# A change to a kernel

A Trainium2 kernel in raw Bass. Each change is traced through the code before it is run; then its result is given, and at the end why.

## The inputs

From the reference program:

~~~python
kernel_name = 'mk_gnn_preln_d4_gnn_r32_7e534f'
~~~

The reference program's inputs, by name, type and shape:

~~~text
x: float32 [3125, 128]
src: int32 [50000]
dst: int32 [50000]
edge_attr_32: float32 [50000, 32]
edge_attr_64: float32 [50000, 64]
edge_type_5: int32 [50000]
node_type_3: int32 [3125]
L0_gnn_We: float32 [3, 64, 128]
L0_gnn_be: float32 [3, 128]
L0_gnn_W1: float32 [3, 128, 128]
L0_gnn_b1: float32 [3, 128]
L0_gnn_W2: float32 [3, 128, 128]
L0_gnn_b2: float32 [3, 128]
L0_gnn_gamma: float32 [3, 128]
L0_gnn_beta: float32 [3, 128]
L1_gnn_WQ: float32 [5, 128, 128]
L1_gnn_WK: float32 [5, 128, 128]
L1_gnn_WV: float32 [5, 128, 128]
L1_gnn_a_vec: float32 [256]
L2_gnn_W_Q: float32 [3, 8, 16, 16]
L2_gnn_W_K: float32 [3, 8, 16, 16]
L2_gnn_W_V: float32 [3, 8, 16, 16]
L2_gnn_W_edge: float32 [5, 8, 16, 16]
L2_gnn_mu: float32 [8, 5]
L2_gnn_W_out: float32 [128, 128]
L2_gnn_b_out: float32 [128]
L2_gnn_ln1_g: float32 [128]
L2_gnn_ln1_b: float32 [128]
L2_gnn_W1: float32 [128, 512]
L2_gnn_b1: float32 [512]
L2_gnn_W2: float32 [512, 128]
L2_gnn_b2: float32 [128]
L2_gnn_ln2_g: float32 [128]
L2_gnn_ln2_b: float32 [128]
L3_gnn_W1: float32 [128, 288]
L3_gnn_b1: float32 [128]
L3_gnn_W2: float32 [128, 128]
L3_gnn_b2: float32 [128]
L3_gnn_Wu: float32 [128, 128]
L3_gnn_bu: float32 [128]
L3_gnn_gamma: float32 [128]
L3_gnn_beta: float32 [128]
~~~

## The kernel

This version passes the check below. Parts that the changes do not touch are left out, as marked.

~~~python
from contextlib import ExitStack
import numpy as np
import concourse.bass as bass
from concourse import mybir
F32 = mybir.dt.float32
I32 = mybir.dt.int32
BF16 = mybir.dt.bfloat16
U8 = mybir.dt.uint8
ALU = mybir.AluOpType
ACT = mybir.ActivationFunctionType
DVE, PE = mybir.EngineType.DVE, mybir.EngineType.PE
AX = mybir.AxisListType.X
P = 128
N, E, D = 3125, 50000, 128
NBLK = (N + P - 1) // P
NPAD = NBLK * P
LASTROWS = N - (NBLK - 1) * P
EA, EB = 64, 32
NREL, NTYPE, NHEAD = 5, 3, 8
HD = D // NHEAD
# ... lines 21 to 32 left out
NG = NPAD // G
NG4 = 4
GT = NT // NG4
NCODE = NBLK * NREL
T1W = D + 4
EAB = EA + EB
W2N = D + NHEAD
# ... lines 40 to 42 left out
def build(nc, a, out):
    ctx = ExitStack()
    with ctx:
# ... lines 46 to 53 left out
        tab0 = dram("table_gine", [NPAD, D])
        tab1 = dram("table_rel", [NPAD * NREL, D])
        slotrow = dram("slot_rows", [2, NT, P], BF16)
        vals = dram("slot_values", [NB, P, B * D])
        resets = dram("reset_rows", [NT, NHEAD, P])
        tab2 = dram("table_keys_values", [NPAD * NREL, 2 * D])
        tab3 = dram("table_msg", [NPAD, D])
# ... lines 61 to 69 left out
        score = sb("score", [P, NT * NHEAD])
        X = sb("X", [P, NBLK, D])
        HA = sb("HA", [P, NBLK * (D + W2N)])
        H, AG = HA[:, 0:NPAD].rearrange("p (b d) -> p b d", b=NBLK), HA[:, NPAD:NBLK * (D + W2N)]
        MX = sb("MX", [P, NBLK, NHEAD])
        last = sb("last", [P, NBLK], I32)
        iota_b = sb("iota_b", [P, P], BF16)
# ... lines 77 to 79 left out
        KP = sb("KP", [P, 3, NCODE], BF16)
# ... lines 81 to 83 left out
        arena = sb("arena", [P, 5 * NPAD])
# ... lines 85 to 95 left out
        rz = sb("rz", [B * NHEAD, 4, P])
        sf = sb("sf", [B * NHEAD, 2, P])
# ... lines 98 to 104 left out
        ps = ctx.enter_context(nc.psum_tensor("ps", [P, 8, 512], F32))
        aren = arena[:, :]
        T = [aren[:, i * NPAD:(i + 1) * NPAD] for i in range(5)]
# ... lines 108 to 201 left out
        def run(eng, stages, of=0):
            deep = max(lag for lag, _ in stages)
# ... lines 204 to 225 left out
        def blocks_of(eng, which, t):
            _, values = nc.values_load_multi_w_load_instructions(
# ... lines 228 to 230 left out
        class Sems:
            def __init__(self, p, *names, gath=False, ea=False):
                self.of = {n: sem(f"{p}_{n}") for n in names}
# ... lines 234 to 275 left out
        XL = AG[:, 0:NPAD].rearrange("p (b d) -> p b d", b=NBLK)
# ... lines 277 to 285 left out
        relw = aren[:, NPAD:NPAD + 2 * NREL * D]
# ... lines 287 to 304 left out
        relsum = psf[:, 0:NPAD].rearrange("p (b d) -> p b d", b=NBLK)
# ... lines 306 to 312 left out
        muv = small[:, 0, 0:NHEAD * NREL]
        flat_ring, flat_msg = (v[:, :, :, :].rearrange("p a b d -> p (a b d)") for v in (ring, msg))
        QB = [v[:, 0:NPAD // 2].bitcast(BF16).rearrange("p (b d) -> p b d", b=NBLK) for v in (flat_ring, flat_msg, AG)]
# ... lines 316 to 319 left out
        kvring = aren[:, NPAD:NPAD + 4 * B * 2 * D].rearrange("p (s j w) -> p s j w", s=4, j=B)
        MXP = T[3][:, 0:NBLK * 3 * NHEAD // 2].bitcast(BF16).rearrange("p (b i g) -> p b i g", b=NBLK, i=3)
        mx_rest = T[3][:, 2 * NPAD // 4:2 * NPAD // 4 + NBLK * NHEAD].rearrange("p (b g) -> p b g", b=NBLK)
        densum = psf[:, NPAD:NPAD + NBLK * NHEAD].rearrange("p (b g) -> p b g", b=NBLK)
# ... lines 324 to 329 left out
        def _(sp):
# ... lines 331 to 371 left out
            for l in range(3):
# ... lines 373 to 394 left out
                if l == 1:
# ... lines 396 to 399 left out
                    for g in range(NG4):
                        sp.dma_start(resets[g * GT:(g + 1) * GT], RSD[:, g, :].unsqueeze(1).to_broadcast([GT, NHEAD, P])).then_inc(rowsd_out, 16)
# ... lines 402 to 425 left out
            for h in range(NHEAD):
# ... lines 427 to 431 left out
            for h in range(NHEAD):
                s = slice(h * HD, (h + 1) * HD)
                load(WEb[s, :, s], a["L2_gnn_W_edge"][:, h].rearrange("t d f -> d t f"))
            load(muv, a["L2_gnn_mu"].rearrange("h r -> (h r)").rearrange("(a c) -> a c", a=1).to_broadcast([P, NHEAD * NREL]))
# ... lines 436 to 514 left out
        def _(pool):
# ... lines 516 to 579 left out
        def _(dve):
# ... lines 581 to 586 left out
            def norm(src, dst, relu=False, gb=False):
                for _ in norm_parts(src, dst, relu, gb):
# ... lines 589 to 622 left out
            ch(V.tensor_copy(iota_b[:, :], idx5[:, 0:P]))
# ... lines 624 to 692 left out
            for _ in other:
# ... lines 694 to 708 left out
            def onehots(made, used, buf, count=lambda t: t.n):
                def body(t):
                    for _ in range(3):
# ... lines 712 to 825 left out
            split([KP[:, i, :] for i in range(3)], ps[:, 4, 0:NCODE], rest[:, 0:NCODE])
# ... lines 827 to 875 left out
            def segment_onehots(t):
                if t.late(4):
                    dve.wait_ge(qs2["sums"], t.n - 3)
                tt(ohb[:, t.s4], iota_b[:, :].unsqueeze(1).to_broadcast([P, B, P]),
# ... lines 880 to 902 left out
            for b0 in range(0, NBLK, 5):
                _, at = nc.values_load_multi_w_load_instructions(
# ... lines 905 to 965 left out
            def scan_max(t):
# ... lines 967 to 970 left out
                V.tensor_tensor_scan(sf[:, t.h, :], rz[:, t.s4, :], ps[0:B * NHEAD, 4 + t.h, 0:P], 0.0, ALU.add, ALU.max).then_inc(qm["scanned"], 1)
# ... lines 972 to 1004 left out
            ch(V.memset(gm[:, :, :, NHEAD:NHEAD + 1], 1.0))
# ... lines 1006 to 1019 left out
            for b in range(NBLK):
                for part, r0, nr in ((0, 0, 4), (1, 4, 1)):
# ... lines 1022 to 1024 left out
                    for r in range(r0, r0 + nr):
                        ins = tt(kwb[:, b % 2, r, :].rearrange("p (h d) -> p h d", h=NHEAD),
                                 ps[:, 4 + 2 * (b % 2) + part, (r - r0) * D:(r - r0 + 1) * D].rearrange("p (h d) -> p h d", h=NHEAD),
                                 muv.rearrange("p (h r) -> p h r", h=NHEAD)[:, :, r:r + 1].to_broadcast([P, NHEAD, HD]), ALU.mult)
# ... lines 1029 to 1032 left out
            def tr_score(t):
                ch_tr.start(t.k)
                s = small3[:, t.s4, 0:B * NHEAD]
# ... lines 1036 to 1046 left out
                ch_tr.step(V.tensor_scalar(score[:, bass.ds(t.k * (B * NHEAD), B * NHEAD)], s, 0.0, None, ALU.add))
                yield
                ch_tr.done()
            run(dve, [(9, acc_max(NHEAD)), (3, tr_score), (5, scan_max), (6, end_onehots), (1, max_dst_onehots)])
# ... lines 1051 to 1060 left out
            def tr_logit(t):
# ... lines 1062 to 1065 left out
                own = small4[:, t.s4, 0:B * NHEAD]
                ch_tl.step(V.reduce_sum(own.rearrange("p (j g) -> p j g", j=B),
                                        ps[:, 7, 0:B * 3 * NHEAD].rearrange("p (j i g) -> p j g i", j=B, i=3), AX))
# ... lines 1069 to 1071 left out
                ch_tl.step(tt(small3[:, t.s4, 0:B * NHEAD], score[:, bass.ds(t.k * (B * NHEAD), B * NHEAD)], own, ALU.subtract))
# ... lines 1073 to 1075 left out
            def tr_message(t):
                dve.wait_ge(qt["exp"], t.n + 1)
                dve.wait_ge(values_in[t.s4], t.u * 16 + 16)
                tt(msg[:, t.s4, :, 0:D].rearrange("p j (g d) -> p j g d", g=NHEAD),
                   ring[:, t.s4, :, 0:D].rearrange("p j (g d) -> p j g d", g=NHEAD),
                   msg[:, t.s4, :, D:W2N].unsqueeze(3).to_broadcast([P, B, NHEAD, HD]), ALU.mult).then_inc(qt["messages"], 1)
# ... lines 1082 to 1084 left out
            rden = T[4][:, 0:NBLK * NHEAD].rearrange("p (b g) -> p b g", b=NBLK)
            ch(V.tensor_scalar(rden, den, 1e-10, None, ALU.add))
            ch(V.reciprocal(rden, rden))
            for g in range(NHEAD):
# ... lines 1089 to 1127 left out
        def _(act):
# ... lines 1129 to 1265 left out
            def picked(t):
# ... lines 1267 to 1269 left out
                A.activation(gm[:, t.s4, :, 0:NHEAD], ps[:, t.h, 0:B * NHEAD].rearrange("p (j g) -> p j g", j=B), ACT.Copy).then_inc(qm["picked"], 1)
# ... lines 1271 to 1277 left out
            def tr_exp(t):
# ... lines 1279 to 1281 left out
                A.activation(msg[:, t.s4, :, D:W2N], small3[:, t.s4, 0:B * NHEAD].rearrange("p (j g) -> p j g", j=B), ACT.Exp).then_inc(qt["exp"], 1)
# ... lines 1283 to 1299 left out
            hid = [T[2], T[3], T[4], AG[:, 0:NPAD]]
# ... lines 1301 to 1333 left out
        def _(pe):
# ... lines 1335 to 1406 left out
                pe.wait_ge(dve_made, slot_fields)
                for w, v in enumerate((KE, dl[:, :], S_)):
                    for g in range(NG4):
                        ins = M.transpose(ps[0:GT, 4 + w, g * P:(g + 1) * P], v[:, g * GT:(g + 1) * GT], ident[:, :])
                ins.then_inc(pe_made, 1)
                pe.wait_ge(dve_made, ends_set)
                for g in range(NG4):
                    M.transpose(ps[:, 7, g * GT:(g + 1) * GT], NEK[:, g, 1:P + 1], ident[0:GT, 0:GT])
                    ins = M.transpose(ps[:, 4, g * GT:(g + 1) * GT], NED[:, g, 1:P + 1], ident[0:GT, 0:GT])
                ins.then_inc(pe_made, 1)
            for l in range(3):
                join.to(f"weights{l}")
                if l == 1:
                    turn_rows()
                if l == 0:
                    run(pe, [(9, seg_gine), (6, edge_terms), (2, moved), (0, keys_spread)], l)
                else:
                    run(pe, [(2, seg_gine), (0, edge_terms)], l)
                join.to(f"gine{l}")
                turn_all(XL)
                join.to(f"sumT{l}")
                product((wt[:, D:2 * D], T[1]))
                join.to(f"hiddenT{l}")
                product((wt[:, 2 * D:3 * D], T[2]))
                join.to(f"outT{l}")
                turned_back(T[3])
            join.to("rel_weights")
            turn_all(H)
            join.to("rel_T")
            for r in range(2 * NREL):
                c = 0 if r < NREL else 1
                ins = M.matmul(ps[:, 4, r:r + 1], relw[:, r * D:(r + 1) * D], col[:, c:c + 1], start=True, stop=True)
            ins.then_inc(relv_ps, 1)
            join.to("rel_vectors")
            kq = ps[:, 4, 0:2 * NCODE].rearrange("p (c b r) -> p c b r", c=2, b=NBLK)
            for b in range(NBLK):
                ins = M.matmul(kq[:, :, b, :], T[0][:, b * P:(b + 1) * P], wt[:, NREL * D:NREL * D + 2 * NREL], start=True, stop=True)
            ins.then_inc(pe_made, 1)
            for b in range(NBLK):
                s = 2 * (b % 2)
                hb = T[0][:, b * P:(b + 1) * P]
                if b >= 2:
                    pe.wait_ge(rows_rdy, b - 1)
                M.matmul(ps[:, s, :], hb, wt[:, 0:512], start=True, stop=True)
                M.matmul(ps[:, s + 1, 0:D], hb, wt[:, 512:NREL * D], start=True, stop=True).then_inc(vt_ps, 1)
            pe.wait_ge(dve_made, kq_set)
            def lookups(t):
                pe.wait_ge(ql["onehotT"], t.n + 1)
                if t.late(2):
                    pe.wait_ge(ql["picked"], t.n * B - B)
                    pe.wait_ge(ql["q_copied"], t.n - 1)
                blocks = blocks_of(pe, PE, t)
                for j in range(B):
                    by_src, by_dst = (oT[:, t.h, w, j * P:(j + 1) * P] for w in range(2))
                    for i in range(3):
                        M.matmul(ps[:, 5 + t.h, j * NCODE:(j + 1) * NCODE], by_src, KP[:, i, :], start=(i == 0), stop=(i == 2))
                    ins = M.matmul(ps[:, 4 + 3 * t.h, j * 3 * NREL:(j + 1) * 3 * NREL], by_dst,
                                   QP[:, bass.ds(blocks[j], 1), :, :].rearrange("p a i r -> p (a i r)"), start=True, stop=True)
                ins.then_inc(ql["node"], 1)
            run(pe, [(2, lookups)])
            pe.wait_ge(dve_made, sc_set)
            for g in range(NG4):
                ins = M.transpose(ps[0:GT, 0, g * P:(g + 1) * P], S_[:, g * GT:(g + 1) * GT], ident[:, :])
            ins.then_inc(pe_made, 1)
            pe.wait_ge(dve_made, seg_set)
            for w, v in enumerate((FR[:, 1:513], DR)):
                for g in range(NG4):
                    ins = M.transpose(ps[:, 1 + w, g * GT:(g + 1) * GT], v[:, g * P:(g + 1) * P], ident[0:GT, 0:GT])
            ins.then_inc(pe_made, 1)
            pe.wait_ge(dve_made, gm_set)
            def segment_sums(t):
                pe.wait_ge(qs2["onehot"], t.n + 1)
                if t.late(2):
                    pe.wait_ge(qs2["copied"], t.n - 1)
                for j in range(B):
                    o = 9 * NREL * j
                    ins = M.matmul(ps[:, 3 + t.h, o:o + 9 * NREL], ohb[:, t.s4, j, :],
                                   GM[:, bass.ds(t.k * B + j, 1), :, :].rearrange("p a i c -> p (a i c)"), start=True, stop=True)
                ins.then_inc(qs2["sums"], 1)
            run(pe, [(1, segment_sums)])
            pe.wait_ge(qs2["copied"], NB)
            any_row = X[0:1, 0:4, :].rearrange("p b d -> p (b d)")
            for z in range(7):
# ... lines 1490 to 1495 stand in the diff
                    pe.wait_ge(qa["picked"], t.n)
                blocks = blocks_of(pe, PE, t)
                for j in range(B):
                    ins = M.matmul(ps[:, 7, j * 6 * NREL:(j + 1) * 6 * NREL], oT[:, t.h, 0, j * P:(j + 1) * P],
                                   MRP[:, bass.ds(blocks[j], 1), :, :, :].rearrange("p a c i r -> p (a c i r)"), start=True, stop=True)
                ins.then_inc(qa["node"], 1)
            def att_sums(t):
                pe.wait_ge(qa["onehot"], t.n + 1)
                pe.wait_ge(rel_in[t.s4], t.u * 16 + 16)
                blocks = blocks_of(pe, PE, t)
                for j in range(B):
# ... lines 1507 to 1512 stand in the diff
                ins = M.matmul(ps[:, z, 0:n], b2row[0:1, :], any_row[:, 0:n], start=False, stop=True)
            ins.then_inc(pe_made, 1)
            join.to("rel_out")
            def turn_onehot(q, count, made="onehot", buf=oh):
                def body(t):
                    pe.wait_ge(q[made] if made else onehot_tr, count(t) + 1)
                    if t.has(2):
                        pe.wait_ge(q["onehotT"], count(t) - 1)
                    for j in range(B):
                        ins = M.transpose(ps[:, t.h, j * P:(j + 1) * P], buf[:, t.s4 % buf.shape[1], j, :], ident[:, :])
                    ins.then_inc(q["turned"], 1)
                return body
            def turn_scores(t):
                pe.wait_ge(qm["scores"], t.n + 1)
                if t.late(2):
                    pe.wait_ge(qm["scanned"], t.n - 1)
                M.transpose(ps[0:B * NHEAD, 4 + t.h, 0:P], small3[:, t.s4, 0:B * NHEAD], ident[:, :]).then_inc(qm["rows"], 1)
            def turn_maxima(t):
                pe.wait_ge(qm["scanned"], t.n + 1)
                if t.late(2):
                    pe.wait_ge(qm["picked"], t.n - 1)
                pe.sem_inc(pe_go, 1)
                M.transpose(ps[:, t.h, 0:B * NHEAD], sf[:, t.h, :], ident[0:B * NHEAD, 0:B * NHEAD]).then_inc(qm["back"], 1)
            def max_lookups(t):
                pe.wait_ge(qm["onehotT"], t.n + 1)
                if t.late(2):
                    pe.wait_ge(qm["scores"], t.n - 1)
                blocks = blocks_of(pe, PE, t)
                for j in range(B):
                    for i in range(3):
                        ins = M.matmul(ps[:, 2 + t.h, j * P:(j + 1) * P], oT[:, t.h, 0, j * P:(j + 1) * P],
                                       QB[i][:, bass.ds(blocks[j], 1), :].rearrange("p a d -> p (a d)"), start=(i == 0), stop=(i == 2))
                ins.then_inc(qm["node"], 1)
            def max_sums(t):
                pe.wait_ge(qm["onehot"], t.n + 1)
                pe.wait_ge(qm["picked"], t.n + 1)
                if t.late(2):
                    pe.wait_ge(qm["ch_acc"], t.n * 2 - 2)
                for j in range(B):
                    ins = M.matmul(ps[:, 6 + t.h, 9 * j:9 * j + 9], oh[:, t.s4, j, :], gm[:, t.s4, j, 0:9], start=True, stop=True)
                ins.then_inc(qm["sums"], 1)
            def node_rows(q, rhs, out_of, count, free):
                def body(t):
                    pe.wait_ge(q["onehotT"], count(t) + 1)
                    if t.has(2):
                        pe.wait_ge(q[free], t.n - 1)
                    blocks = blocks_of(pe, PE, t)
                    for j in range(B):
                        ins = M.matmul(out_of(t, j), ohT[:, t.h, j, :], rhs(blocks[j]), start=True, stop=True)
                    ins.then_inc(q["node"], 1)
                return body
            def rows_at(v, w):
                return lambda b: v[:, bass.ds(b, 1), 0:w].rearrange("p a w -> p (a w)")
            own = lambda t: t.n
            def pair(w):
                return lambda t, j: ps[:, 4 + 2 * t.h + j // 2, (j % 2) * 256:(j % 2) * 256 + w]
            join.to("tr_masked")
            turn_all(T3[3])
            turn_all(T3[4])
            turn_all(XL)
            join.to("tr_T")
            product(*[(WKb[:, t, :], T[t]) for t in range(NTYPE)])
            join.to("tr_keysT")
            for b in range(NBLK):
                s = group()
                for t in range(NTYPE):
                    ins = M.matmul(ps[:, s, 0:2 * D], T[t][:, b * P:(b + 1) * P], WQV[:, t, :], start=(t == 0), stop=(t == NTYPE - 1))
                ins.then_inc(pn_full, 1)
            join.to("tr_qv")
            for b in range(NBLK):
                kb, s = T[3][:, b * P:(b + 1) * P], 4 + 2 * (b % 2)
                if b >= 2:
                    pe.wait_ge(vals_rdy, 2 * (b - 1))
                M.matmul(ps[:, s, :], kb, WE[:, 0:512], start=True, stop=True).then_inc(kw_ps, 1)
                M.matmul(ps[:, s + 1, 0:D], kb, WE[:, 512:NREL * D], start=True, stop=True).then_inc(kw_ps, 1)
            join.to("tr_values")
            run(pe, [(8, max_sums), (2, max_lookups), (4, turn_scores), (6, turn_maxima)])
            join.to("tr_zero")
            for z in range(7):
                n = min(512, NPAD + NBLK * NHEAD - z * 512)
                M.matmul(ps[:, z, 0:n], b2row[0:1, :], wt[0:1, 0:n], start=True, stop=False)
            def tr_lookups(t):
                pe.wait_ge(qt["onehotT"], t.n + 1)
                if t.late(1):
                    pe.wait_ge(qt["picked"], t.n)
                blocks = blocks_of(pe, PE, t)
                for j in range(B):
                    ins = M.matmul(ps[:, 7, j * 3 * NHEAD:(j + 1) * 3 * NHEAD], oT[:, t.h, 0, j * P:(j + 1) * P],
                                   MXP[:, bass.ds(blocks[j], 1), :, :].rearrange("p a i g -> p (a i g)"), start=True, stop=True)
                ins.then_inc(qt["node"], 1)
            def tr_into(t):
                pe.wait_ge(qt["onehot"], t.n + 1)
                pe.wait_ge(qt["messages"], t.n + 1)
                pe.sem_inc(pe_go, 1)
                blocks = blocks_of(pe, PE, t)
                for j in range(B):
                    M.matmul(psf[:, bass.ds(blocks[j] * D, D)], oh[:, t.s4, j, :], msg[:, t.s4, j, 0:D], start=False, stop=False)
# ... lines 1610 to 1615 stand in the diff
                ins = M.matmul(ps[:, z, 0:n], b2row[0:1, :], wt[0:1, 0:n], start=False, stop=True)
            ins.then_inc(pe_made, 1)
            join.to("tr_mean")
            turn_all(T3[0])
            join.to("tr_meanT")
            product((wt[:, 0:D], T[1]))
            join.to("tr_mixT")
            turned_back(T[2])
            join.to("tr_norm1")
            turn_all(T3[0])
            join.to("tr_norm1T")
            for c in range(4):
                product((wt[:, D + c * D:D + (c + 1) * D], T[1]))
            join.to("tr_hiddenT")
            hid = [T[2], T[3], T[4], AG[:, 0:NPAD]]
            product(*[(wt[:, D + FF + c * D:D + FF + (c + 1) * D], hid[c]) for c in range(4)])
            join.to("tr_ffT")
            turned_back(T[1])
            join.to("mp_weights")
            turn_all(H)
            join.to("mp_T")
            for g in range((NBLK + 3) // 4):
                s, n = group(), min(4, NBLK - 4 * g)
                for j in range(n):
                    hb = T[0][:, (4 * g + j) * P:(4 * g + j + 1) * P]
                    ins = M.matmul(ps[:, s, j * P:(j + 1) * P], hb, wt[:, D:2 * D], start=True, stop=True)
                ins.then_inc(pn_full, 1)
                if g >= 2:
                    pe.wait_ge(nt_free, g - 1)
                for j in range(n):
                    hb = T[0][:, (4 * g + j) * P:(4 * g + j + 1) * P]
                    ins = M.matmul(ps[:, 4 + g % 2, j * P:(j + 1) * P], hb, wt[:, 2 * D:3 * D], start=True, stop=True)
                ins.then_inc(nt_ps, 1)
            join.to("mp_table")
            def nd_mp(t):
                pe.wait_ge(qp["onehotT"], t.n + 1)
                pe.wait_ge(qp.ea[t.h], t.i * 16 + 16)
                if t.late(2):
                    pe.wait_ge(qp["added"], t.n - 1)
                blocks = blocks_of(pe, PE, t)
                for j in range(B):
                    o = ps[:, 2 + t.h, j * P:(j + 1) * P]
                    M.matmul(o, ear[:, t.h, j * P:(j + 1) * P], wt[:, 0:D], start=True, stop=False)
                    ins = M.matmul(o, ohT[:, t.h, j, :], rows_at(T3[2], D)(blocks[j]), start=False, stop=True)
                ins.then_inc(qp["node"], 1)
            run(pe, [(3, sums(qp, D + 1, pair(D + 1))), (1, nd_mp), (0, turn_onehot(qp, own))])
            join.to("mp")
            turn(lambda b: agg3[:, b, 0:D])
            turn(lambda b: agg3[:, b, D:D + 1], cols=1)
            join.to("mp_sumT")
            product((wt[:, 3 * D:4 * D], T[3]), (b2row[0:1, :], T[4][0:1]))
            join.to("mp_msgT")
            product((wt[:, 4 * D:5 * D], T[0]))
            join.to("mp_updT")
            turned_back(T[1])
            join.to("mp_out")
_INS = ["x", "src", "dst", "edge_attr_32", "edge_attr_64", "edge_type_5", "node_type_3",
        "L0_gnn_We", "L0_gnn_be", "L0_gnn_W1", "L0_gnn_b1", "L0_gnn_W2", "L0_gnn_b2", "L0_gnn_gamma", "L0_gnn_beta",
        "L1_gnn_WV", "L1_gnn_a_vec",
        "L2_gnn_W_Q", "L2_gnn_W_K", "L2_gnn_W_V", "L2_gnn_W_edge", "L2_gnn_mu", "L2_gnn_W_out", "L2_gnn_b_out",
        "L2_gnn_ln1_g", "L2_gnn_ln1_b", "L2_gnn_W1", "L2_gnn_b1", "L2_gnn_W2", "L2_gnn_b2", "L2_gnn_ln2_g", "L2_gnn_ln2_b",
        "L3_gnn_b1", "L3_gnn_b2", "L3_gnn_bu", "L3_gnn_gamma", "L3_gnn_beta"]
_TURNED = {"WKT": ("L1_gnn_WK", (0, 2, 1)), "WQT": ("L1_gnn_WQ", (0, 2, 1)), "W3T": ("L3_gnn_W1", (1, 0)),
           "W32T": ("L3_gnn_W2", (1, 0)), "WuT": ("L3_gnn_Wu", (1, 0))}
def kernel(**inputs):
    import concourse.bacc as _bacc
    from concourse.bass_utils import run_bass_kernel_spmd as _run
    nc = _bacc.Bacc("TRN2", target_bir_lowering=False, num_devices=1)
    arrays, args = {}, {}
    laid = {name: inputs[name] for name in _INS}
    laid.update({name: np.transpose(inputs[of], axes) for name, (of, axes) in _TURNED.items()})
    for name, v in laid.items():
        v = np.ascontiguousarray(v)
        arrays[f"in_{name}"] = v
        args[name] = nc.dram_tensor(f"in_{name}", v.shape, mybir.dt.from_np(v.dtype), kind="ExternalInput").ap()
    out = nc.dram_tensor("out_x", (N, D), F32, kind="ExternalOutput").ap()
    build(nc, args, out)
    r = _run(nc, [arrays], core_ids=[0])
    return r.results[0]["out_x"]
~~~

## The check

Each version is built for the chip and then run in the instruction-level simulator with its race detector on. The run must end, and the outputs must be finite and agree with the reference within bounds. A version can fail by a data race, a semaphore race, a deadlock, NaN or inf, wrong values, a read of memory that it has not written, or a refusal by the build. The simulator fills memory that was never written with NaN and refuses most reads of bytes that still belong to an earlier tile.

## Change 1, to the kernel above

~~~diff
--- before.py
+++ after.py
@@ -1490,6 +1490,9 @@
                 n = min(512, NPAD - z * 512)
                 M.matmul(ps[:, z, 0:n], b2row[0:1, :], any_row[:, 0:n], start=True, stop=False)
             pe.wait_ge(dve_made, mr_set)
+            def keep_busy(n):
+                for _ in range(n):
+                    M.matmul(ps[:, 7, 120:495], iota_b[:, :], KP[:, :, :].rearrange("p i c -> p (i c)"), start=True, stop=True)
             def att_lookups(t):
                 pe.wait_ge(qa["onehotT"], t.n + 1)
                 if t.late(1):
@@ -1507,6 +1510,8 @@
                     ins = M.matmul(psf[:, bass.ds(blocks[j] * D, D)], oh[:, t.s4, j, :],
                                    ring[:, t.s4, j, 0:D], start=False, stop=False)
                 ins.then_inc(qa["sums"], 1)
+                keep_busy(4)
+            keep_busy(14)
             run(pe, [(6, att_sums), (2, att_lookups)])
             for z in range(7):
                 n = min(512, NPAD - z * 512)
@@ -1610,6 +1615,8 @@
                     ins = M.matmul(psf[:, bass.ds(blocks[j] * NHEAD + NPAD, NHEAD)], oh[:, t.s4, j, :], msg[:, t.s4, j, D:W2N],
                                    start=False, stop=False)
                 ins.then_inc(qt["sums"], 1)
+                keep_busy(3)
+            keep_busy(14)
             run(pe, [(5, tr_into), (2, tr_lookups)])
             for z in range(7):
                 n = min(512, NPAD + NBLK * NHEAD - z * 512)
~~~

### Trace

1. Hunks.
 - Hunk 1 defines `keep_busy(n)`: n matmuls into `ps[:, 7, 120:495]`, stationary `iota_b`, moving `KP`, no wait and no increment.
 - Hunk 2 adds `keep_busy(4)` at the end of `att_sums` and `keep_busy(14)` before that loop.
 - Hunk 3 adds `keep_busy(3)` at the end of `tr_into` and `keep_busy(14)` before that loop.
 - No semaphore count or allocation changes.

2. Shapes. NBLK = 25, NCODE = 125, so `KP` flattens to 375 columns and 120:495 is 375 wide. 375 fp32 is 1500 bytes inside one 2 KiB bank. `iota_b` is [128,128] BF16, as is `KP`. Both operands are in SBUF and the output is in PSUM, so the instruction is legal.

3. Are the operands written? `iota_b` is filled by `V.tensor_copy(iota_b[:, :], idx5[:, 0:P])`, and `KP` by `split([KP[:, i, :] for i in range(3)], ...)`. PE already read `KP` in `lookups`, after `kq_set`. Both are their own `sb` tensors, not arena views. No printed line rewrites them later, so this is not a read of unwritten memory.

4. Does `start=True` damage a sum? The Trainium skill's PSUM page says it clears the written bits of the whole bank on the quadrants written. The open sums are `psf[:, 0:3200]` (banks 0 to 6, bank 6 up to column 128), and the denominators reach 3400, still bank 6. Bank 7 holds only lookup results, each a single matmul with `start=True, stop=True`. B is 4 (the 96 columns of `j*3*NHEAD`, with `rz` of B*NHEAD rows), so lookups use 0:120 in the first loop and 0:96 in the second. No byte overlap and no lost partial sum.

5. Initial fillers. In the first loop `pe.wait_ge(dve_made, mr_set)` stands before the 14. In the second, `join.to("tr_zero")` stands before the zeroing and the 14. Earlier bank 7 readers belong to phases behind those waits, although the join bodies are left out. These are less suspicious than the loop fillers.

6. Who reads bank 7 inside the loop? In the second loop `tr_logit` does, with `V.reduce_sum(..., ps[:, 7, 0:B * 3 * NHEAD]...)` on VectorE. The original protects it with `if t.late(1): pe.wait_ge(qt["picked"], t.n)` ahead of the next lookup. The new fillers carry no such wait.

7. Trips of `run(pe, [(5, tr_into), (2, tr_lookups)])`, taking the stages of a trip in list order.
 - Trip 2: lookups(0). Trips 3 and 4: lookups(1), lookups(2), each waiting for the preceding picked.
 - Trip 5: tr_into(0) waits `qt["onehot"]` ≥ 1 and `qt["messages"]` ≥ 1, does its sums, then three fillers write bank 7. Lookup 2 was finished on trip 4 and incremented `qt["node"]`; its reader `tr_logit(2)` may be running. The wait picked ≥ 3 comes only afterwards, in lookups(3).
 - Middle trip 100: fillers follow tr_into(95), while lookup 97's result is open to VectorE. The waits give messages ≥ 96, not picked ≥ 98.
 - The last drain trips have no new lookup, but the trip right after the final lookup has the same exposure.

8. Does messages(n) imply picked(n+2)? Only if VectorE issues message n after logit n+2. `tr_message` itself waits for `qt["exp"]` ≥ n+1, which concerns its own tile. VectorE's lags for this run are left out. The printed lists put the deeper stage first here; under that form message n precedes logit n+2 in one trip, leaving the read unordered. No printed line closes the question.

9. First loop: `run(pe, [(6, att_sums), (2, att_lookups)])`. On trip 6 att_sums(0) waits `qa["onehot"]` ≥ 1 and `rel_in`, then runs four fillers. Lookup 3 was issued on trip 5, and its reader signals picked = 4, which PE awaits only in lookups(4), after the fillers. `onehot` ≥ 1 would have to imply picked ≥ 4, a distance of three tiles. The body on VectorE is left out, and no printed wait provides that.

10. Do disjoint columns save it? The Trainium skill's PSUM page says a TensorE write and a VectorE or ScalarE access in the same bank and quadrant collide even at disjoint columns, and that the guard must be by bank. Both accesses span all 128 partitions, so all four quadrants are shared. Columns 120:495 avoid byte overlap only.

11. Deadlock and semaphores: the fillers neither wait nor increment, so counts are unchanged. At the tail, the later matmuls that increment `pe_made` complete after the fillers, since matmuls complete in program order.

12. Weighing. Values, operands and counts hold. The remaining fault is a filler write into bank 7 while the lookup's reader is still on that bank, met first in the attention loop at about trip 6 and again in the transformer loop. Only unseen stage lags could close it. Forecast: a data race in the form of a PSUM bank conflict.

Verdict before the run: it fails with a data race (chance of passing: 30 in 100).

### Result

The version failed with a data race.

~~~text
PsumBankConflict: PSUM bank conflict (core 0): PE WRITE(ps) and the earlier DVE READ(ps) both use PSUM bank 7, partitions 0-31, and nothing orders them: the earlier instruction is DVE instruction #4082 and engine PE is only synchronized with DVE instructions through #4076.
Prior Instruction I-15788 : DVE TensorTensor wait:S[att_node]>=4 out=[dt.float32@mraw_set+512:[[1024, 128], [1, 120]]] in=[dt.float32@ps_set+3584:[[4096, 128], [1, 120]], dt.bfloat16@TY_set+60:[[2080, 128], [5, 4], [0, 6], [1, 5]]] op=AluOpType.mult  update:S[att_chain]++1
Current Instruction I-24172 :  PE Matmult out=[dt.float32@ps_set+3704:[[4096, 128], [1, 375]]] in=[dt.bfloat16@KP_set:[[375, 128], [1, 375]], dt.bfloat16@iota_b_set:[[128, 128], [1, 128]]] start_tensor_calc=True stop_tensor_calc=True tile_size=(128, 128) tile_position=(0, 0) 
~~~

## Trying a fix

Steps 9 and 10 found it: DVE #4082, waiting `att_node` >= 4, reads lookup 3 at columns 0:120 of bank 7, while PE knows DVE only through #4076. Fillers must follow the `picked` wait; steps 7 and 8 show the same slip in `tr_into`.

~~~diff
--- before.py
+++ after.py
@@ -1498,4 +1498,5 @@
                 if t.late(1):
                     pe.wait_ge(qa["picked"], t.n)
+                keep_busy(4)
                 blocks = blocks_of(pe, PE, t)
                 for j in range(B):
@@ -1511,5 +1512,4 @@
                                    ring[:, t.s4, j, 0:D], start=False, stop=False)
                 ins.then_inc(qa["sums"], 1)
-                keep_busy(4)
             keep_busy(14)
             run(pe, [(6, att_sums), (2, att_lookups)])
@@ -1601,4 +1601,5 @@
                 if t.late(1):
                     pe.wait_ge(qt["picked"], t.n)
+                keep_busy(3)
                 blocks = blocks_of(pe, PE, t)
                 for j in range(B):
@@ -1616,5 +1617,4 @@
                                    start=False, stop=False)
                 ins.then_inc(qt["sums"], 1)
-                keep_busy(3)
             keep_busy(14)
             run(pe, [(5, tr_into), (2, tr_lookups)])
~~~

Each group of loop fillers after the first lookup's now follows the wait that already frees bank 7 for the next lookup, and precedes that lookup's matmuls and its `node` increment. No wait or count is added, so no deadlock is expected. The four drain trips without lookups lose their fillers. The remaining risk is the 14 fillers before the transformer loop, if `join.to("tr_zero")` leaves a bank 7 reader open; that is unlikely. Chance of passing: 90 in 100.

The patched version passed the check.

The run bears out fillers placed after `picked` in both loops, though neither loop's move was run alone; the version was not run on a chip. The patch cures the fault and gives up the fillers' overlap with bank 7's readers. "The four drain trips" fits attention only: the transformer has three, and each loop's filler count is unchanged. That `join.to("tr_zero")` covers the 14 fillers was guessed from left-out lines; the check found no conflict there.

## Why change 1 failed

The Trainium skill's PSUM page decides this: a TensorE write and a VectorE read in one bank and quadrant must be ordered, even at disjoint columns. Before the change, each bank 7 write in these loops after the first lookup's stood behind a `picked` wait. A chip would be harmed whenever the accesses overlap: that page gives `PSUM_COLLISION`, status 1004 and mostly wrong data for the colliding read.

The trace in hindsight. Step 9 decided it, with step 10 supplying the bank rule. Step 8's remark that "The printed lists put the deeper stage first here" holds for PE's lists in these two loops, but is no rule for VectorE's order: `run(dve, [(9, ...), (3, tr_score), (5, scan_max), ...])` puts 3 before 5.

Steps 8 and 9 left VectorE's order open because its lags and some of its stage bodies are not printed. The failing run settles that for the attention loop only, so the fix's words that steps 7 and 8 "show the same slip" in `tr_into` claim more than was known. The patched version orders the fillers of both loops, so its pass does not tell whether the transformer loop's old place, in steps 6 to 8, would have conflicted. Step 5's judgement of the initial fillers rested on left-out join bodies; they stand unmoved in the patched version, which passed.

To carry over. When dummy matmuls are added to a pipelined loop, check every VectorE or ScalarE read and write of the target PSUM bank in the quadrants that the filler writes, and find what orders each one before or after the filler; unused columns of a bank that another engine accesses give no protection.
